# A change to a kernel

A Trainium2 kernel in raw Bass. Each change is traced through the code before it is run; then its result is given, and at the end why.

## The inputs

From the reference program:

~~~python
kernel_name = 'mk_adj_preln_d2_adj_r2_fb5e5c'
~~~

The reference program's inputs, by name, type and shape:

~~~text
x: float32 [128, 64, 256]
adj: float32 [64, 64]
L0_gnn_Wq: float32 [256, 256]
L0_gnn_Wk: float32 [256, 256]
L0_gnn_Wv: float32 [256, 256]
L1_gnn_w3_w: float32 [256, 512]
L1_gnn_w3_b: float32 [256]
L1_gnn_u3_w: float32 [256, 256]
L1_gnn_u3_b: float32 [256]
L1_gnn_w4_w: float32 [256, 512]
L1_gnn_w4_b: float32 [256]
L1_gnn_w5_w: float32 [256, 512]
L1_gnn_w5_b: float32 [256]
L1_gnn_u5_w: float32 [256, 256]
L1_gnn_u5_b: float32 [256]
~~~

## The kernel

This version passes the check below. Parts that the changes do not touch are left out, as marked.

~~~python
import concourse.bass as bass
from concourse import mybir
from collections import namedtuple
from contextlib import ExitStack
Use = namedtuple("Use", "n prev own")
BY_DVE_SEM, BY_ACT_SEM = 0, 1
def gated_graph_kernel(nc, x, adj, adj_t, wq, wk, wv_t, w3_t, b3, u3_t, bu3, w4_t, b4, w5_t, b5,
                       u5_t, bu5, out):
    f32 = mybir.dt.float32
    f32r = mybir.dt.float32r
    ALU = mybir.AluOpType
    ACT = mybir.ActivationFunctionType
    P = 128
    B, N, D = x.shape
    C = D // P
    Q = 4
    T = Q * P
# ... lines 18 to 28 stand in the diff
                 "norm Y", "adj 5", "adj 0"]
    FEA_END = ["adj 1", "adj 2", "adj 3", "adj 4"]
    BY_ACT = ("step 1", "step 2", "step 3", "step 4")
    def tok_use(names, at, i, n0, act0):
        n, act = n0 + at, act0 + sum(name in BY_ACT for name in names[:at])
        by_act = (BY_ACT_SEM, i * len(BY_ACT), act)
        by_dve = (BY_DVE_SEM, i * (len(TOK_ROUND) - len(BY_ACT)), n - act)
# ... lines 36 to 42 left out
    def use_in_round(name, i):
        if name in TOK_ROUND:
            return tok_use(TOK_ROUND, TOK_ROUND.index(name), i, len(TOK_START), 0)
        return i * len(FEA_ROUND) + (len(FEA_START) + FEA_ROUND.index(name))
# ... lines 47 to 51 left out
    with ctx:
        def sb(name, shape, dt=f32):
            return ctx.enter_context(nc.sbuf_tensor(name, shape, dt))
        def sem(name):
            return ctx.enter_context(nc.semaphore(name))
# ... lines 57 to 59 left out
        adjT = sb("adjT", [P, P])
        mask = sb("mask", [P, Q, P])
# ... lines 62 to 67 left out
        b_z = sb("b_z", [P, C])
        b_c = sb("b_c", [P, C])
# ... lines 70 to 75 stand in the diff
        a_hi = [sb(f"a_hi{s}", [P, C, T], f32r) for s in range(2)]
        a_lo = [sb(f"a_lo{s}", [P, C, T], f32r) for s in range(2)]
        o_s = [sb(f"o_s{s}", [P, Q, D]) for s in range(2)]
# ... lines 79 to 81 left out
        c_s = sb("c_s", [P, C, T])
        d_s = sb("d_s", [P, C, T])
        rh = sb("rh", [P, C, T])
# ... lines 85 to 101 stand in the diff
        vare = [sb(f"vare{n}", [P, Q]) for n in range(2)]
        rstd = [sb(f"rstd{n}", [P, Q]) for n in range(2)]
        shift = [sb(f"shift{n}", [P, Q]) for n in range(2)]
# ... lines 105 to 113 left out
        gate = ctx.enter_context(nc.psum_tensor("gate", [P, C, T], f32))
        cand = ctx.enter_context(nc.psum_tensor("cand", [P, C, T], f32))
# ... lines 116 to 123 stand in the diff
        const_zero, const_ready = sem("const_zero"), sem("const_ready")
        sum3_ready = sem("sum3_ready")
        m_full, w_sum, w_hi_ready, w_lo_ready, bias_ready = (
            sem("m_full"), sem("w_sum"), sem("w_hi_ready"), sem("w_lo_ready"), sem("bias_ready"))
        tok_full, fea_full, fea_taken = sem("tok_full"), sem("fea_full"), sem("fea_taken")
        tok_taken = [sem("tok_taken_dve"), sem("tok_taken_act")]
        r_full, z_full, c_full = sem("r_full"), sem("z_full"), sem("c_full")
        r_ready, z_ready, c_ready = sem("r_ready"), sem("z_ready"), sem("c_ready")
        rh_ready, rh_hi_ready, rh_lo_ready = sem("rh_ready"), sem("rh_hi_ready"), sem("rh_lo_ready")
        diff_ready, prod_ready, upd_ready = sem("diff_ready"), sem("prod_ready"), sem("upd_ready")
        h_hi_ready, a_hi_ready = sem("h_hi_ready"), sem("a_hi_ready")
        h_lo_ready = sem("h_lo_ready")
        h_new_ready = sem("h_new_ready")
        resid_ready = sem("resid_ready")
        bn_ready = [sem("bn_ready0"), sem("bn_ready1")]
        mv_ready = [sem("mv_ready0"), sem("mv_ready1")]
        vare_ready = [sem("vare_ready0"), sem("vare_ready1")]
# ... lines 141 to 149 stand in the diff
        block = ctx.enter_context(nc.Block())
        def graph_pair(q):
            return slice(q * P, (q + 1) * P)
        @block.sync
        def _(sp):
            def load_x(g, s):
                sp.dma_start(x_s[s][:], x_g[g]).then_inc(x_in[s], 16)
# ... lines 157 to 162 stand in the diff
            sp.dma_start(raw["q"].rearrange("p (c n) -> p c n", c=C),
                         wq.rearrange("(c p) n -> p c n", p=P)).then_inc(attn_w_in, 16)
            sp.dma_start(raw["k"].rearrange("p (c n) -> p c n", c=C),
# ... lines 166 to 169 left out
            sp.wait_ge(const_zero, 1)
            for e in range(2):
                part = slice(e * N, (e + 1) * N)
                sp.dma_start(adjT[part, part], adj_t).then_inc(adj_in, 16)
                for q in range(Q):
                    sp.dma_start(mask[part, q, part], adj).then_inc(adj_in, 16)
            for name, src in (("w4", w4_t), ("w3", w3_t), ("w5", w5_t)):
                sp.dma_start(raw[name][:].rearrange("p a (c n) -> p (a c) n", n=D),
                             src.rearrange("(c p) n -> p c n", p=P)).then_inc(gate_w_in, 16)
            for name, src in (("u3", u3_t), ("u5", u5_t)):
                sp.dma_start(raw[name].rearrange("p (c n) -> p c n", c=C),
                             src.rearrange("(c p) n -> p c n", p=P)).then_inc(gate_w_in, 16)
            for n, src in enumerate((b3, bu3, b4, b5, bu5)):
                sp.dma_start(b_in[:, n, :], src).then_inc(bias_in, 16)
            with sp.Fori(0, PAIRS - 1) as i:
# ... lines 185 to 191 stand in the diff
            for s in range(2):
                sp.wait_ge(stored[s], 16 * PAIRS + 16)
        @block.gpsimd
        def _(pool):
            nc.gpsimd.memset(adjT[:], 0.0)
            nc.gpsimd.memset(mask[:], 0.0).then_inc(const_zero, 1)
# ... lines 198 to 206 left out
            def inverse_norm(n):
                pool.wait_ge(fea_taken, 2 * n + 2)
# ... lines 209 to 235 left out
        def _(pe):
# ... lines 237 to 243 left out
            def linear(dst, n, o, hi, lo, start, stop):
                for c in range(C):
                    last = product(dst, weight(n, c, o), (hi[:, c, :], lo[:, c, :]),
# ... lines 247 to 253 left out
            def tok_done(n):
                which, count = n.own
                pe.wait_ge(tok_taken[which], 2 * count + 2)
            def fea_wait(n, b):
                if isinstance(n, int) and n == 0:
                    return
                pe.wait_ge(fea_taken, 2 * n + (b - 1))
            def transpose_hx(g, n):
                pe.wait_ge(hx_ready, Q * (g + 1))
                for c in range(C):
                    tok_wait(n, c)
# ... lines 265 to 273 stand in the diff
            def values(g, n):
                for b in range(2):
                    tok_wait(n, b)
                    for q in range(HQ * b, HQ * b + HQ):
                        for c in range(C):
# ... lines 279 to 295 stand in the diff
                fea_wait(n_fea, 1)
                for q in range(Q):
                    last = nc.tensor.matmul(fea[:, 1, q:q + 1], sq[:, q, :], ones[:], start=True, stop=True)
                last.then_inc(fea_full, 2)
            def weighted_sum(g, n_tok, n_v):
                pe.wait_ge(S_hi_ready, g + 1)
                pe.wait_ge(S_lo_ready, g + 1)
                pe.wait_ge(v_hi_ready, 2 * g + 2)
                tok_done(n_v)
                for b in range(2):
                    tok_wait(n_tok, b)
                    for q in range(HQ * b, HQ * b + HQ):
                        last = product(tok[:, q, :], (S_hi[:, q, :], S_lo[:, q, :]),
                                       (v_hi[:, q, :], v_lo[:, q, :]), True, True)
                    last.then_inc(tok_full, 1)
            def transpose_state(w, o, n):
                pe.wait_ge(upd_ready, 2 * w)
                for b in range(2):
                    tok_wait(n, b)
                    for q in range(HQ * b, HQ * b + HQ):
# ... lines 316 to 326 stand in the diff
                    tok_wait(n, c)
                    for q in range(Q):
                        last = nc.tensor.transpose(tokT[:, c, graph_pair(q)], h0[s][:, q, c * P:(c + 1) * P], ident[:])
                    last.then_inc(tok_full, 1)
            def reset_gate(w, s, n_a):
                pe.wait_ge(h_hi_ready, 2 * w + 2)
# ... lines 333 to 337 left out
                pe.wait_ge(fea_taken, 2 * n_a + 2)
# ... lines 339 to 358 left out
                for o in range(C):
                    linear(cand[:, o, :], "u5", o, rh_hi, rh_lo, False, True).then_inc(c_full, 1)
# ... lines 361 to 367 stand in the diff
                    tok_done(use("step 1"))
                    adjacency(0, t_s, use("adj 1"))
# ... lines 370 to 382 stand in the diff
                    adjacency(0, t_s, use("adj 2"))
# ... lines 384 to 391 stand in the diff
                elif k == 3:
                    if attention:
                        weighted_sum(2 * i + 2, use("sum X"), use("v X"))
                    pe.wait_ge(h_lo_ready, 8 * i + 4)
                    reset_gate(w, s, use("adj 2"))
                    transpose_state(w, o, use("step 3"))
                    update_gate(w, s)
                    tok_done(use("step 3"))
# ... lines 400 to 410 stand in the diff
                    transpose_state(w, o, use("step 4"))
                    update_gate(w, s)
                    tok_done(use("step 4"))
                    adjacency(0, t_s, use("adj 4"))
# ... lines 415 to 422 stand in the diff
                elif k == 5:
                    if attention:
                        weighted_sum(2 * i + 3, use("sum Y"), use("v Y"))
                    pe.wait_ge(h_lo_ready, 8 * i + 8)
                    reset_gate(w, s, use("adj 4"))
                    transpose_state(w, o, use("final 5"))
# ... lines 429 to 450 stand in the diff
                for e in range(C):
                    last = nc.tensor.matmul(gate[:, 0, c * D:(c + 1) * D], raw["q"][:, e * D + c * P:e * D + (c + 1) * P],
                                            raw["k"][:, e * D:(e + 1) * D], start=e == 0, stop=e == C - 1)
            last.then_inc(m_full, 1)
            pe.wait_ge(const_ready, 1)
            n = use_in_start
            transpose_hx(0, n("split x 0"))
            pe.wait_ge(w_lo_ready, 1)
# ... lines 459 to 471 stand in the diff
            adjacency(1, h0[0], n("adj first"))
            pe.wait_ge(w_lo_ready, 4)
            norms(1, n("norm 1"))
# ... lines 475 to 479 left out
            pe.wait_ge(h0_ready, 2 * Q)
            transpose_new(1, 1, n("new 0"))
# ... lines 482 to 487 stand in the diff
                window(i + 1, 0, lambda name: use_in_round(name, i))
            for k in (1, 2, 3, 4):
# ... lines 490 to 493 left out
        def _(act):
            def copy(dst, src):
                return nc.scalar.activation(dst, src, ACT.Copy)
            def tok_wait(n, b):
                act.wait_ge(tok_full, 2 * n.n + (b + 1))
            def fea_wait(n, b):
                act.wait_ge(fea_full, 2 * n + (b + 1))
# ... lines 501 to 529 stand in the diff
                for c in range(C):
                    act.wait_ge(upd_ready, 2 * w + (c - 1))
                    copy(h_hi[o][:, c, :], h[o][:, c, :]).then_inc(h_hi_ready, 1)
            def take_tok(n):
                for b in range(2):
                    tok_wait(n, b)
                    copy(t_s[:, HQ * b:HQ * b + HQ, :], tok[:, HQ * b:HQ * b + HQ, :]).then_inc(tok_taken[BY_ACT_SEM], 1)
# ... lines 537 to 546 stand in the diff
                    nc.scalar.activation(r_s[:, c, :], gate[:, c, :], ACT.Sigmoid,
                                         bias=b_r[:, c:c + 1]).then_inc(r_ready, 1)
            def split_rh(w):
                for c in range(C):
                    act.wait_ge(rh_ready, 2 * w + (c + 1))
                    copy(rh_hi[:, c, :], rh[:, c, :]).then_inc(rh_hi_ready, 1)
            def update_sigmoid(w):
                if not (isinstance(w, int) and w == 0):
                    act.wait_ge(upd_ready, 2 * w)
                for c in range(C):
                    act.wait_ge(z_full, 2 * w + (c + 1))
                    nc.scalar.activation(z_s[:, c, :], gate[:, c, :], ACT.Sigmoid,
                                         bias=b_z[:, c:c + 1]).then_inc(z_ready, 1)
            def candidate_tanh(w):
                for c in range(C):
                    act.wait_ge(c_full, 2 * w + (c + 1))
                    nc.scalar.activation(c_s[:, c, :], cand[:, c, :], ACT.Tanh,
                                         bias=b_c[:, c:c + 1]).then_inc(c_ready, 1)
            def window(i, k, use, attention=True, new=True):
                w, s, o = 6 * i + k, k % 2, 1 - k % 2
                if k == 1:
                    split_state(w, o)
                    reset_sigmoid(w)
                    take_tok(use("step 1"))
# ... lines 571 to 645 stand in the diff
            nc.scalar.activation(fence[:, 3:4], ones[:], ACT.Sigmoid)
# ... lines 647 to 670 stand in the diff
            act.wait_ge(bias_ready, 3)
            split_weight(3, "w5", sum5)
            split_weight(0, "u5", raw["u5"])
            reset_sigmoid(0)
# ... lines 675 to 681 stand in the diff
            with act.Fori(0, PAIRS - 1) as i:
                for k in (1, 2, 3, 4, 5):
# ... lines 684 to 689 left out
        def _(dve):
            def sub(dst, a, b):
                return nc.vector.tensor_tensor(dst, a, b, ALU.subtract)
            def tok_wait(n, b):
                dve.wait_ge(tok_full, 2 * n.n + (b + 1))
            def fea_wait(n, b):
                dve.wait_ge(fea_full, 2 * n + (b + 1))
# ... lines 697 to 700 left out
            def statistics(n, g, s, at):
# ... lines 702 to 705 left out
                for q in range(Q):
                    nc.vector.bn_stats(bn[n][:, q, :], x_s[s][:, q, :]).then_inc(bn_ready[n], 1)
# ... lines 708 to 713 left out
                nc.vector.tensor_scalar(vare[n][:], mv[n][:, :, 1], EPS, None, ALU.add).then_inc(vare_ready[n], 1)
            def shifts(n, g):
# ... lines 716 to 743 stand in the diff
            def take_norm(n):
                fea_wait(n, 1)
                nc.vector.tensor_copy(norm2[:], fea[:, 1, 0:Q]).then_inc(fea_taken, 2)
            def add_attention(g, s, n):
                dve.wait_ge(rnorm_ready, g + 1)
                for q in range(Q):
                    tok_wait(n, q // HQ)
                    last = nc.vector.scalar_tensor_tensor(x_s[s][:, q, :], tok[:, q, :], rnorm[:, q:q + 1],
                                                          x_s[s][:, q, :], ALU.mult, ALU.add)
                    if q % HQ == HQ - 1:
                        last.then_inc(tok_taken[BY_DVE_SEM], 1)
            def split_state(w, o):
                for c in range(C):
                    dve.wait_ge(h_hi_ready, 2 * w + (c + 3))
                    sub(h_lo[o][:, c, :], h[o][:, c, :], h_hi[o][:, c, :]).then_inc(h_lo_ready, 1)
# ... lines 759 to 765 stand in the diff
                    sub(h_lo[s][:, c, :], tokT[:, c, :], h_hi[s][:, c, :]).then_inc(tok_taken[BY_DVE_SEM], 1)
            def add_resid(g, s, n, stores):
                dve.wait_ge(resid_ready, g + 1)
                dve.wait_ge(stored[s], stores * 16 + 16)
                for b in range(2):
                    part = slice(HQ * b, HQ * b + HQ)
                    tok_wait(n, b)
                    nc.vector.tensor_tensor(o_s[s][:, part, :], tok[:, part, :], resid[s][:, part, :],
                                            ALU.add).then_inc(tok_taken[BY_DVE_SEM], 1)
            def update(w, o):
                for c in range(C):
                    dve.wait_ge(c_ready, 2 * w + (c - 1))
                    sub(d_s[:, c, :], c_s[:, c, :], h[o][:, c, :]).then_inc(diff_ready, 1)
                for c in range(C):
                    dve.wait_ge(z_ready, 2 * w + (c - 1))
                    dve.wait_ge(diff_ready, 2 * w + (c - 1))
                    nc.vector.tensor_tensor(d_s[:, c, :], z_s[:, c, :], d_s[:, c, :], ALU.mult).then_inc(prod_ready, 1)
# ... lines 783 to 785 left out
            def reset_state(w, s):
                for c in range(C):
                    dve.wait_ge(r_ready, 2 * w + (c + 1))
                    nc.vector.tensor_tensor(rh[:, c, :], r_s[:, c, :], h[s][:, c, :], ALU.mult).then_inc(rh_ready, 1)
            def split_rh(w):
                for c in range(C):
                    dve.wait_ge(rh_hi_ready, 2 * w + (c + 1))
                    sub(rh_lo[:, c, :], rh[:, c, :], rh_hi[:, c, :]).then_inc(rh_lo_ready, 1)
            def window(i, k, use, attention=True, new=True):
                w, s, o = 6 * i + k, k % 2, 1 - k % 2
                if k == 1:
                    update(w, o)
                    split_state(w, o)
                    dve.wait_ge(h_new_ready, 4 * i + 4)
# ... lines 800 to 802 left out
                    if attention:
                        shifts(0, 2 * i + 2)
# ... lines 805 to 826 stand in the diff
                    update(w, o)
                    if attention:
# ... lines 829 to 833 left out
                    if attention:
                        statistics(1, 2 * i + 2, 0, use("sum X"))
# ... lines 836 to 856 stand in the diff
                        take_norm(use("norm Y"))
# ... lines 858 to 860 left out
                    add_resid(2 * i, 0, use("final 5"), i)
# ... lines 862 to 870 stand in the diff
                    if new:
                        split_a(w + 1, o, 1)
                else:
                    update(w, o)
                    add_resid(2 * i - 1, 1, use("final 0"), i - 1)
# ... lines 876 to 899 stand in the diff
            add_attention(0, 0, n("sum 0"))
# ... lines 901 to 915 stand in the diff
            nc.vector.tensor_tensor(sum5, raw["w5"][:, 0, :], raw["w5"][:, 1, :], ALU.add).then_inc(w_sum, 1)
            dve.wait_ge(bias_in, 16 * 5)
            for dst, (m1, m2) in ((b_r, (2, 1)), (b_z, (0, 1)), (b_c, (3, 4))):
                nc.vector.tensor_tensor(dst[:], b_in[:, m1, :], b_in[:, m2, :], ALU.add).then_inc(bias_ready, 1)
# ... lines 920 to 926 left out
            dve.wait_ge(h_new_ready, 2)
# ... lines 928 to 934 stand in the diff
                for k in (1, 2, 3, 4, 5):
                    window(i, k, lambda name: use_in_round(name, i))
# ... lines 937 to 966 left out
~~~

## The check

Each version is built for the chip and then run in the instruction-level simulator with its race detector on. The run must end, and the outputs must be finite and agree with the reference within bounds. A version can fail by a data race, a semaphore race, a deadlock, NaN or inf, wrong values, a read of memory that it has not written, or a refusal by the build. The simulator fills memory that was never written with NaN and refuses most reads of bytes that still belong to an earlier tile. The race detector takes semaphore waits and drains, with what follows from them, as order. Queue order serves between TensorE's matmuls and transposes, except in the row-tile case below; on another engine it does not order a compute instruction's write after an earlier compute instruction's read, whatever the distance. It also counts as data races, when nothing orders them, two engines on one PSUM bank and 32-partition quadrant, reads included; two matmuls from different row tiles of one tiling mode into one bank and quadrant; and two Pool instructions in which different Q7 cores both read or both write the same 16 partitions, the cores being counted from each operand's start partition. A wait on an engine's compute instruction covers its earlier compute instructions. Most reads of SBUF or PSUM bytes last written under another tensor's name are refused, padding included.

## Change 1, to the kernel above

~~~diff
--- before.py
+++ after.py
@@ -18,11 +18,12 @@
     G = B * N // T
     PAIRS = G // 2
     EPS = 1e-5
+    K = 32
+    BL = P // K
     x_g = x.rearrange("b n d -> (b n) d").rearrange("(g q p) d -> g p q d", q=Q, p=P)
     out_g = out.rearrange("b n d -> (b n) d").rearrange("(g q p) d -> g p q d", q=Q, p=P)
     TOK_START = ["split x 0", "v 0", "split x 1", "sum 0", "v 1", "new first", "sum 1", "new 0"]
-    TOK_ROUND = ["step 1", "split x X", "step 2", "v X", "sum X", "step 3", "split x Y", "step 4", "v Y",
-                 "sum Y", "final 5", "new 5", "final 0", "new 0"]
+    TOK_ROUND = ["step 1", "step 2", "v X", "sum X", "step 3", "step 4", "v Y", "sum Y", "final 5", "final 0"]
     TOK_END = ["step 1", "step 2", "step 3", "step 4", "final 5", "final 0"]
     FEA_START = ["q 0", "rel 0", "norm 0", "q 1", "rel 1", "adj first", "norm 1", "adj 0"]
     FEA_ROUND = ["adj 1", "q X", "adj 2", "rel X", "norm X", "adj 3", "q Y", "adj 4", "rel Y",
@@ -70,6 +71,7 @@
         x_s = [sb(f"x_s{s}", [P, Q, D]) for s in range(2)]
         resid = [sb(f"resid{s}", [P, Q, D]) for s in range(2)]
         h0 = [sb(f"h0{s}", [P, Q, D]) for s in range(2)]
+        h0_back = sb("h0_back", [P, BL, K, Q, C])
         h = [sb(f"h{s}", [P, C, T]) for s in range(2)]
         h_hi = [sb(f"h_hi{s}", [P, C, T], f32r) for s in range(2)]
         h_lo = [sb(f"h_lo{s}", [P, C, T], f32r) for s in range(2)]
@@ -85,17 +87,16 @@
         rh_hi = sb("rh_hi", [P, C, T], f32r)
         rh_lo = sb("rh_lo", [P, C, T], f32r)
         hx = sb("hx", [P, Q, D])
+        hx_back = sb("hx_back", [P, BL, Q, C, K])
+        hxT = sb("hxT", [P, C, T])
         hxT_hi = sb("hxT_hi", [P, C, T], f32r)
         hxT_lo = sb("hxT_lo", [P, C, T], f32r)
-        q_s = sb("q_s", [P, 2, C, T], f32r)
-        q_hi, q_lo = q_s[:, 0, :, :], q_s[:, 1, :, :]
+        q_s = sb("q_s", [P, C, T])
         v_hi = sb("v_hi", [P, Q, D], f32r)
         v_lo = sb("v_lo", [P, Q, D], f32r)
         S = sb("S", [P, Q, P])
         S_hi = sb("S_hi", [P, Q, P], f32r)
         S_lo = sb("S_lo", [P, Q, P], f32r)
-        S_sum = sb("S_sum", [P, Q, P])
-        S_aside = sb("S_aside", [P, Q, P])
         sq = sb("sq", [P, Q, P])
         bn = [sb(f"bn{n}", [P, Q, 6]) for n in range(2)]
         mv = [sb(f"mv{n}", [P, Q, 2]) for n in range(2)]
@@ -116,8 +117,13 @@
         tok = ctx.enter_context(nc.psum_tensor("tok", [P, Q, D], f32))
         fea = ctx.enter_context(nc.psum_tensor("fea", [P, C, T], f32))
         tokT = tok[:].rearrange("p (c a) d -> p c (a d)", c=C)
-        feaA = fea[:].rearrange("p c (a h n) -> p (c a) h n", h=2, n=P)
+        feaS = fea[:, 0, :].rearrange("p (q n) -> p q n", n=P)
         HQ = Q // 2
+        hx_trip = nc.dram_tensor("hx_trip", (G, P, Q * D), f32, kind="Internal").ap()
+        h0_trip = nc.dram_tensor("h0_trip", (G, P, Q * D), f32, kind="Internal").ap()
+        hx_b = hx[:].rearrange("p q d -> p (q d)").rearrange("p (b q c f) -> p c b f q", b=BL, q=Q, c=C)
+        h0_m = [t[:].rearrange("p q d -> p (q d)").rearrange("p (m q c) -> p m q c", q=Q, c=C) for t in h0]
+        h0_b = [t.rearrange("p (b f) q c -> p c b f q", b=BL) for t in h0_m]
         attn_w_in, adj_in, gate_w_in, bias_in = sem("attn_w_in"), sem("adj_in"), sem("gate_w_in"), sem("bias_in")
         x_in = [sem("x_in0"), sem("x_in1")]
         stored = [sem("stored0"), sem("stored1")]
@@ -141,9 +147,11 @@
         rstd_ready = [sem("rstd_ready0"), sem("rstd_ready1")]
         shift_ready = [sem("shift_ready0"), sem("shift_ready1")]
         hx_ready, h0_ready = sem("hx_ready"), sem("h0_ready")
-        hxT_hi_ready, q_hi_ready, v_hi_ready = sem("hxT_hi_ready"), sem("q_hi_ready"), sem("v_hi_ready")
-        S_aside_ready, S_ready, S_hi_ready, S_lo_ready = (
-            sem("S_aside_ready"), sem("S_ready"), sem("S_hi_ready"), sem("S_lo_ready"))
+        hxT_hi_ready, v_hi_ready = sem("hxT_hi_ready"), sem("v_hi_ready")
+        hx_out, hx_in, hxT_turned, hxT_lo_ready = sem("hx_out"), sem("hx_in"), sem("hxT_turned"), sem("hxT_lo_ready")
+        hxT_copied = sem("hxT_copied")
+        h0_out, h0_in, h_lo_new = sem("h0_out"), sem("h0_in"), sem("h_lo_new")
+        S_hi_ready, S_lo_ready = sem("S_hi_ready"), sem("S_lo_ready")
         sq_ready = sem("sq_ready")
         rnorm_ready = sem("rnorm_ready")
         fence_done = [sem(f"fence_done{n}") for n in range(3)]
@@ -157,6 +165,22 @@
             def store(g, s, n_final):
                 sp.wait_ge(tok_taken[n_final.own[0]], 2 * n_final.own[1] + 2)
                 sp.dma_start(out_g[g], o_s[s][:]).then_inc(stored[s], 16)
+            def blocks_back(back, trip, done):
+                for b in range(BL):
+                    sp.dma_start(back[b * K:(b + 1) * K].rearrange("t a x y z -> t a (x y z)"),
+                                 trip.rearrange("(a t) (b x) -> b t a x", t=K, b=BL)[b]).then_inc(done, 16)
+            def turn_hx(g):
+                sp.wait_ge(hx_ready, Q * (g + 1))
+                sp.dma_start(hx_trip[g], hx[:].rearrange("p q d -> p (q d)")).then_inc(hx_out, 16)
+                sp.wait_ge(hxT_hi_ready, 2 * g)
+                sp.wait_ge(hx_out, 16 * (g - 1))
+                blocks_back(hx_back, hx_trip[g], hx_in)
+            def turn_h0(g, s):
+                sp.wait_ge(h0_ready, Q * (g + 1))
+                sp.dma_start(h0_trip[g], h0[s][:].rearrange("p q d -> p (q d)")).then_inc(h0_out, 16)
+                sp.wait_ge(h_new_ready, 2 * g)
+                sp.wait_ge(h0_out, 16 * (g - 1))
+                blocks_back(h0_back, h0_trip[g], h0_in)
             for s in range(2):
                 sp.sem_inc(stored[s], 16)
             load_x(0, 0)
@@ -185,7 +209,11 @@
                 for s in range(2):
                     sp.wait_ge(resid_ready, 2 * i + (s + 1))
                     load_x(2 * i + 2 + s, s)
+                turn_hx(2 * i + 2)
+                turn_hx(2 * i + 3)
+                turn_h0(2 * i + 2, 0)
                 store(2 * i, 0, use_in_round("final 5", i))
+                turn_h0(2 * i + 3, 1)
                 store(2 * i + 1, 1, use_in_round("final 0", i))
             store(G - 2, 0, use_in_end("final 5"))
             store(G - 1, 1, use_in_end("final 0"))
@@ -265,9 +293,12 @@
                     for q in range(Q):
                         last = nc.tensor.transpose(tokT[:, c, graph_pair(q)], hx[:, q, c * P:(c + 1) * P], ident[:])
                     last.then_inc(tok_full, 1)
-            def queries(g, n, n_hx):
+            def queries(g, n, n_hx=None):
                 pe.wait_ge(hxT_hi_ready, 2 * g + 2)
-                tok_done(n_hx)
+                if n_hx is not None:
+                    tok_done(n_hx)
+                else:
+                    pe.wait_ge(hxT_lo_ready, 2 * g - 2)
                 for c in range(C):
                     fea_wait(n, c)
                     linear(fea[:, c, :], "m", c, hxT_hi, hxT_lo, True, True).then_inc(fea_full, 1)
@@ -279,17 +310,14 @@
                             last = product(tok[:, q, :], (hxT_hi[:, c, graph_pair(q)], hxT_lo[:, c, graph_pair(q)]),
                                            (W_hi["v"][:, c, :], W_lo["v"][:, c, :]), c == 0, c == C - 1)
                     last.then_inc(tok_full, 1)
-            def scores(g, n, n_q):
-                pe.wait_ge(q_hi_ready, 2 * g + 2)
+            def scores(n, n_q):
                 pe.wait_ge(fea_taken, 2 * n_q + 2)
                 fea_wait(n, 0)
                 fea_wait(n, 1)
                 for q in range(Q):
                     for c in range(C):
-                        nc.tensor.matmul(feaA[:, q, :, :], hxT_hi[:, c, graph_pair(q)], q_s[:, :, c, graph_pair(q)],
-                                         start=c == 0, stop=False, skip_group_check=True)
-                        last = nc.tensor.matmul(feaA[:, q, 0, :], hxT_lo[:, c, graph_pair(q)], q_hi[:, c, graph_pair(q)],
-                                                start=False, stop=c == C - 1, skip_group_check=True)
+                        last = nc.tensor.matmul(feaS[:, q, :], hxT[:, c, graph_pair(q)], q_s[:, c, graph_pair(q)],
+                                                start=c == 0, stop=c == C - 1)
                 last.then_inc(fea_full, 2)
             def norms(g, n_fea):
                 pe.wait_ge(sq_ready, g + 1)
@@ -316,11 +344,11 @@
                         for c in range(C):
                             last = nc.tensor.transpose(tok[:, q, c * P:(c + 1) * P], h[o][:, c, graph_pair(q)], ident[:])
                     last.then_inc(tok_full, 1)
-            def adjacency(c, src, n):
+            def adjacency(c, src, n, in_blocks=False):
                 fea_wait(n, c)
                 for q in range(Q):
-                    last = nc.tensor.matmul(fea[:, c, graph_pair(q)], src[:, q, c * P:(c + 1) * P], adjT[:],
-                                            start=True, stop=True)
+                    state = src[:, :, q, c] if in_blocks else src[:, q, c * P:(c + 1) * P]
+                    last = nc.tensor.matmul(fea[:, c, graph_pair(q)], state, adjT[:], start=True, stop=True)
                 last.then_inc(fea_full, 1)
             def transpose_new(g, s, n):
                 for c in range(C):
@@ -361,7 +389,7 @@
             def window(i, k, use, attention=True, new=True):
                 w, s, o = 6 * i + k, k % 2, 1 - k % 2
                 if k == 1:
-                    tok_done(use_in_round("new 0", i - 1))
+                    pe.wait_ge(h_lo_new, 4 * i + 4)
                     reset_gate(w, s, use_in_round("adj 0", i - 1))
                     transpose_state(w, o, use("step 1"))
                     update_gate(w, s)
@@ -370,13 +398,9 @@
                     candidate_a(w, s)
                     adjacency(1, t_s, use("adj 1"))
                     candidate_rh(w, s)
-                    if attention:
-                        transpose_hx(2 * i + 2, use("split x X"))
                 elif k == 2:
                     pe.wait_ge(h_lo_ready, 8 * i + 2)
                     reset_gate(w, s, use("adj 1"))
-                    if attention:
-                        queries(2 * i + 2, use("q X"), use("split x X"))
                     transpose_state(w, o, use("step 2"))
                     update_gate(w, s)
                     tok_done(use("step 2"))
@@ -384,8 +408,9 @@
                     adjacency(1, t_s, use("adj 2"))
                     candidate_a(w, s)
                     if attention:
-                        scores(2 * i + 2, use("rel X"), use("q X"))
+                        queries(2 * i + 2, use("q X"))
                         values(2 * i + 2, use("v X"))
+                        scores(use("rel X"), use("q X"))
                     candidate_rh(w, s)
                     if attention:
                         norms(2 * i + 2, use("norm X"))
@@ -400,11 +425,7 @@
                     adjacency(0, t_s, use("adj 3"))
                     adjacency(1, t_s, use("adj 3"))
                     candidate_a(w, s)
-                    if attention:
-                        transpose_hx(2 * i + 3, use("split x Y"))
                     candidate_rh(w, s)
-                    if attention:
-                        queries(2 * i + 3, use("q Y"), use("split x Y"))
                 elif k == 4:
                     pe.wait_ge(h_lo_ready, 8 * i + 6)
                     reset_gate(w, s, use("adj 3"))
@@ -415,8 +436,9 @@
                     adjacency(1, t_s, use("adj 4"))
                     candidate_a(w, s)
                     if attention:
-                        scores(2 * i + 3, use("rel Y"), use("q Y"))
+                        queries(2 * i + 3, use("q Y"))
                         values(2 * i + 3, use("v Y"))
+                        scores(use("rel Y"), use("q Y"))
                     candidate_rh(w, s)
                     if attention:
                         norms(2 * i + 3, use("norm Y"))
@@ -429,22 +451,20 @@
                     update_gate(w, s)
                     if new:
                         pe.wait_ge(h0_ready, Q * (2 * i + 3))
-                        transpose_new(2 * i + 2, o, use("new 5"))
-                        adjacency(0, h0[o], use("adj 5"))
+                        adjacency(0, h0_m[o], use("adj 5"), in_blocks=True)
                     candidate_a(w, s)
                     if new:
-                        adjacency(1, h0[o], use("adj 5"))
+                        adjacency(1, h0_m[o], use("adj 5"), in_blocks=True)
                     candidate_rh(w, s)
                 else:
-                    tok_done(use("new 5"))
+                    pe.wait_ge(h_lo_new, 4 * i + 2)
                     reset_gate(w, s, use("adj 5"))
                     transpose_state(w, o, use("final 0"))
                     update_gate(w, s)
                     pe.wait_ge(h0_ready, Q * (2 * i + 2))
-                    transpose_new(2 * i + 1, o, use("new 0"))
-                    adjacency(0, h0[o], use("adj 0"))
+                    adjacency(0, h0_m[o], use("adj 0"), in_blocks=True)
                     candidate_a(w, s)
-                    adjacency(1, h0[o], use("adj 0"))
+                    adjacency(1, h0_m[o], use("adj 0"), in_blocks=True)
                     candidate_rh(w, s)
             pe.wait_ge(attn_w_in, 48)
             for c in range(C):
@@ -459,13 +479,13 @@
             queries(0, n("q 0"), n("split x 0"))
             pe.wait_ge(w_lo_ready, 2)
             values(0, n("v 0"))
-            scores(0, n("rel 0"), n("q 0"))
+            scores(n("rel 0"), n("q 0"))
             transpose_hx(1, n("split x 1"))
             norms(0, n("norm 0"))
             weighted_sum(0, n("sum 0"), n("v 0"))
             queries(1, n("q 1"), n("split x 1"))
             values(1, n("v 1"))
-            scores(1, n("rel 1"), n("q 1"))
+            scores(n("rel 1"), n("q 1"))
             pe.wait_ge(h0_ready, Q)
             transpose_new(0, 0, n("new first"))
             adjacency(0, h0[0], n("adj first"))
@@ -482,6 +502,7 @@
             adjacency(0, h0[1], n("adj 0"))
             candidate_rh(0, 0)
             adjacency(1, h0[1], n("adj 0"))
+            tok_done(n("new 0"))
             with pe.Fori(0, PAIRS - 1) as i:
                 for k in (1, 2, 3, 4, 5):
                     window(i, k, lambda name: use_in_round(name, i))
@@ -501,29 +522,32 @@
             def split_weight(n, name, src):
                 act.wait_ge(w_sum, n)
                 copy(W_hi[name][:].rearrange("p c n -> p (c n)"), src).then_inc(w_hi_ready, 1)
-            def normalise(n, g, s):
+            def normalise(n, g, s, in_blocks=False):
                 act.wait_ge(shift_ready[n], g + 1)
                 dst, done = (hx, hx_ready) if n == 0 else (h0[s], h0_ready)
+                dst_b = hx_b if n == 0 else h0_b[s]
                 for q in range(Q):
-                    nc.scalar.activation(dst[:, q, :], x_s[s][:, q, :], ACT.Relu, bias=shift[n][:, q:q + 1],
+                    out, src = dst[:, q, :], x_s[s][:, q, :]
+                    if in_blocks:
+                        out = dst_b[:, :, :, :, q]
+                        src = src.rearrange("p (c b f) -> p c b f", c=C, b=BL)
+                    nc.scalar.activation(out, src, ACT.Relu, bias=shift[n][:, q:q + 1],
                                          scale=rstd[n][:, q:q + 1]).then_inc(done, 1)
-            def split_hx(n):
+            def split_hx_start(n):
                 for c in range(C):
                     tok_wait(n, c)
+                    copy(hxT[:, c, :], tokT[:, c, :]).then_inc(hxT_copied, 1)
                     copy(hxT_hi[:, c, :], tokT[:, c, :]).then_inc(hxT_hi_ready, 1)
-            def split_q(n):
-                for c in range(C):
-                    fea_wait(n, c)
-                    copy(q_hi[:, c, :], fea[:, c, :]).then_inc(q_hi_ready, 1)
+            def split_hx(g):
+                for c in range(C):
+                    act.wait_ge(hxT_turned, 2 * g + (c - 3))
+                    copy(hxT_hi[:, c, :], hxT[:, c, :]).then_inc(hxT_hi_ready, 1)
             def split_v(n):
                 for b in range(2):
                     tok_wait(n, b)
                     copy(v_hi[:, HQ * b:HQ * b + HQ, :], tok[:, HQ * b:HQ * b + HQ, :]).then_inc(v_hi_ready, 1)
-            def take_S_aside(n):
-                fea_wait(n, 1)
-                copy(S_aside[:], feaA[:, :, 1, :]).then_inc(S_aside_ready, 1)
-            def split_S(g):
-                act.wait_ge(S_ready, g + 1)
+            def split_S(n):
+                act.wait_ge(fea_taken, 2 * n + 2)
                 copy(S_hi[:], S[:]).then_inc(S_hi_ready, 1)
                 nc.scalar.activation(sq[:], S[:], ACT.Square).then_inc(sq_ready, 1)
             def split_state(w, o):
@@ -537,10 +561,14 @@
             def split_a(s, c, n):
                 fea_wait(n, c)
                 copy(a_hi[s][:, c, :], fea[:, c, :]).then_inc(a_hi_ready, 1)
-            def split_new(s, n):
+            def split_new_start(s, n):
                 for c in range(C):
                     tok_wait(n, c)
                     copy(h_hi[s][:, c, :], tokT[:, c, :]).then_inc(h_hi_ready, 1)
+            def split_new(g, s):
+                for c in range(C):
+                    act.wait_ge(h_new_ready, 2 * g + (c + 1))
+                    copy(h_hi[s][:, c, :], h[s][:, c, :]).then_inc(h_hi_ready, 1)
             def reset_sigmoid(w):
                 for c in range(C):
                     act.wait_ge(r_full, 2 * w + (c + 1))
@@ -571,75 +599,70 @@
                     update_sigmoid(w)
                     split_rh(w)
                     if attention:
-                        normalise(0, 2 * i + 2, 0)
+                        normalise(0, 2 * i + 2, 0, in_blocks=True)
                     split_a(o, 0, use("adj 1"))
                     split_a(o, 1, use("adj 1"))
                     candidate_tanh(w)
-                    if attention:
-                        split_hx(use("split x X"))
                 elif k == 2:
                     split_state(w, o)
                     reset_sigmoid(w)
-                    if attention:
-                        split_q(use("q X"))
                     take_tok(use("step 2"))
-                    split_rh(w)
+                    if attention:
+                        split_hx(2 * i + 2)
+                    split_rh(w)
+                    update_sigmoid(w)
                     split_a(o, 0, use("adj 2"))
                     split_a(o, 1, use("adj 2"))
                     if attention:
-                        take_S_aside(use("rel X"))
-                        split_S(2 * i + 2)
                         split_v(use("v X"))
-                    update_sigmoid(w)
+                        split_S(use("rel X"))
                     candidate_tanh(w)
                 elif k == 3:
                     split_state(w, o)
                     reset_sigmoid(w)
                     take_tok(use("step 3"))
                     if attention:
-                        normalise(0, 2 * i + 3, 1)
+                        normalise(0, 2 * i + 3, 1, in_blocks=True)
                     split_rh(w)
                     split_a(o, 0, use("adj 3"))
                     update_sigmoid(w)
                     split_a(o, 1, use("adj 3"))
                     if attention:
-                        split_hx(use("split x Y"))
-                        normalise(1, 2 * i + 2, 0)
+                        normalise(1, 2 * i + 2, 0, in_blocks=True)
                     candidate_tanh(w)
                 elif k == 4:
-                    if attention:
-                        split_q(use("q Y"))
                     split_state(w, o)
                     reset_sigmoid(w)
                     take_tok(use("step 4"))
+                    if attention:
+                        split_hx(2 * i + 3)
                     split_rh(w)
                     update_sigmoid(w)
                     split_a(o, 0, use("adj 4"))
                     split_a(o, 1, use("adj 4"))
                     if attention:
-                        take_S_aside(use("rel Y"))
-                        split_S(2 * i + 3)
                         split_v(use("v Y"))
+                        split_S(use("rel Y"))
                     candidate_tanh(w)
                 elif k == 5:
                     reset_sigmoid(w)
                     split_rh(w)
                     if new:
-                        split_new(o, use("new 5"))
+                        split_new(2 * i + 2, o)
                     update_sigmoid(w)
                     if new:
                         split_a(o, 0, use("adj 5"))
                         split_a(o, 1, use("adj 5"))
                     candidate_tanh(w)
                     if attention:
-                        normalise(1, 2 * i + 3, 1)
+                        normalise(1, 2 * i + 3, 1, in_blocks=True)
                 else:
                     reset_sigmoid(w)
                     split_rh(w)
-                    split_new(o, use("new 0"))
                     update_sigmoid(w)
                     split_a(o, 0, use("adj 0"))
                     split_a(o, 1, use("adj 0"))
+                    split_new(2 * i + 1, o)
                     candidate_tanh(w)
             n = use_in_start
             act.wait_ge(const_zero, 2)
@@ -647,24 +670,20 @@
             normalise(0, 0, 0)
             act.wait_ge(m_full, 1)
             split_weight(0, "m", gate[:, 0, :])
-            split_hx(n("split x 0"))
+            split_hx_start(n("split x 0"))
             act.wait_ge(attn_w_in, 48)
             split_weight(0, "v", raw["v"])
-            split_q(n("q 0"))
             normalise(0, 1, 1)
             split_v(n("v 0"))
-            take_S_aside(n("rel 0"))
-            split_S(0)
-            split_hx(n("split x 1"))
+            split_S(n("rel 0"))
+            split_hx_start(n("split x 1"))
             act.wait_ge(gate_w_in, 16 * 5)
             split_weight(0, "u3", raw["u3"])
             split_weight(1, "w4", sum4)
-            split_q(n("q 1"))
             normalise(1, 0, 0)
             split_v(n("v 1"))
-            take_S_aside(n("rel 1"))
-            split_new(0, n("new first"))
-            split_S(1)
+            split_new_start(0, n("new first"))
+            split_S(n("rel 1"))
             split_a(0, 0, n("adj first"))
             split_a(0, 1, n("adj first"))
             split_weight(2, "wz", sumz)
@@ -675,7 +694,7 @@
             split_rh(0)
             normalise(1, 1, 1)
             update_sigmoid(0)
-            split_new(1, n("new 0"))
+            split_new_start(1, n("new 0"))
             split_a(1, 0, n("adj 0"))
             split_a(1, 1, n("adj 0"))
             candidate_tanh(0)
@@ -716,28 +735,35 @@
                 dve.wait_ge(rstd_ready[n], g + 1)
                 nc.vector.scalar_tensor_tensor(shift[n][:], mv[n][:, :, 0], -1.0, rstd[n][:],
                                                ALU.mult, ALU.mult).then_inc(shift_ready[n], 1)
-            def split_hx(g, n):
+            def split_hx_start(g, n):
                 for c in range(C):
                     tok_wait(n, c)
+                    dve.wait_ge(hxT_copied, 2 * g + (c + 1))
                     dve.wait_ge(hxT_hi_ready, 2 * g + (c + 1))
                     sub(hxT_lo[:, c, :], tokT[:, c, :], hxT_hi[:, c, :]).then_inc(tok_taken[BY_DVE_SEM], 1)
-            def split_q(g, n):
+            def turn(dst, back, c):
+                return nc.vector.transpose(dst[:, c, :].rearrange("p (q a t) -> p a q t", q=Q, a=BL), back)
+            def turn_hx(g):
+                dve.wait_ge(hx_in, 16 * BL * (g - 1))
+                for c in range(C):
+                    turn(hxT, hx_back[:, :, :, c, :], c).then_inc(hxT_turned, 1)
+            def split_hx(g):
+                for c in range(C):
+                    dve.wait_ge(hxT_hi_ready, 2 * g + (c + 1))
+                    sub(hxT_lo[:, c, :], hxT[:, c, :], hxT_hi[:, c, :]).then_inc(hxT_lo_ready, 1)
+            def take_q(n):
                 for c in range(C):
                     fea_wait(n, c)
-                    dve.wait_ge(q_hi_ready, 2 * g + (c + 1))
-                    sub(q_lo[:, c, :], fea[:, c, :], q_hi[:, c, :]).then_inc(fea_taken, 1)
+                    nc.vector.tensor_copy(q_s[:, c, :], fea[:, c, :]).then_inc(fea_taken, 1)
             def split_v(g, n):
                 for b in range(2):
                     part = slice(HQ * b, HQ * b + HQ)
                     tok_wait(n, b)
                     dve.wait_ge(v_hi_ready, 2 * g + (b + 1))
                     sub(v_lo[:, part, :], tok[:, part, :], v_hi[:, part, :]).then_inc(tok_taken[BY_DVE_SEM], 1)
-            def mask_scores(g, n):
+            def mask_scores(n):
                 fea_wait(n, 1)
-                dve.wait_ge(S_aside_ready, g + 1)
-                nc.vector.tensor_tensor(S_sum[:], feaA[:, :, 0, :], S_aside[:], ALU.add).then_inc(fea_taken, 2)
-                dve.wait_ge(fea_taken, 2 * n + 2)
-                nc.vector.tensor_tensor(S[:], S_sum[:], mask[:], ALU.mult).then_inc(S_ready, 1)
+                nc.vector.tensor_tensor(S[:], feaS, mask[:], ALU.mult).then_inc(fea_taken, 2)
             def split_S(g):
                 dve.wait_ge(S_hi_ready, g + 1)
                 sub(S_lo[:], S[:], S_hi[:]).then_inc(S_lo_ready, 1)
@@ -759,7 +785,15 @@
             def split_a(v, s, c):
                 dve.wait_ge(a_hi_ready, 2 * v + (c + 1))
                 sub(a_lo[s][:, c, :], fea[:, c, :], a_hi[s][:, c, :]).then_inc(fea_taken, 1)
-            def take_new(v, s, n):
+            def turn_h0(g, s):
+                dve.wait_ge(h0_in, 16 * BL * (g - 1))
+                for c in range(C):
+                    turn(h[s], h0_back[:, :, :, :, c].rearrange("p a f q -> p a q f"), c).then_inc(h_new_ready, 1)
+            def split_new(v, s):
+                for c in range(C):
+                    dve.wait_ge(h_hi_ready, 2 * v + (c + 1))
+                    sub(h_lo[s][:, c, :], h[s][:, c, :], h_hi[s][:, c, :]).then_inc(h_lo_new, 1)
+            def take_new_start(v, s, n):
                 for c in range(C):
                     dve.wait_ge(h_hi_ready, 2 * v + (c + 1))
                     nc.vector.tensor_copy(h[s][:, c, :], tokT[:, c, :]).then_inc(h_new_ready, 1)
@@ -805,22 +839,23 @@
                     split_rh(w)
                     split_a(w + 1, o, 0)
                     split_a(w + 1, o, 1)
-                    if attention:
-                        split_hx(2 * i + 2, use("split x X"))
                 elif k == 2:
                     update(w, o)
-                    if attention:
-                        split_q(2 * i + 2, use("q X"))
                     split_state(w, o)
+                    if attention:
+                        turn_hx(2 * i + 2)
                     reset_state(w, s)
+                    if attention:
+                        split_hx(2 * i + 2)
                     split_rh(w)
                     split_a(w + 1, o, 0)
                     split_a(w + 1, o, 1)
                     if attention:
-                        mask_scores(2 * i + 2, use("rel X"))
-                        split_S(2 * i + 2)
+                        take_q(use("q X"))
                         statistics(0, 2 * i + 3, 1, i + 2)
                         split_v(2 * i + 2, use("v X"))
+                        mask_scores(use("rel X"))
+                        split_S(2 * i + 2)
                 elif k == 3:
                     if attention:
                         take_norm(use("norm X"))
@@ -836,21 +871,23 @@
                     split_a(w + 1, o, 0)
                     split_a(w + 1, o, 1)
                     if attention:
-                        split_hx(2 * i + 3, use("split x Y"))
                         shifts(1, 2 * i + 2)
                 elif k == 4:
                     update(w, o)
-                    if attention:
-                        split_q(2 * i + 3, use("q Y"))
+                    split_state(w, o)
+                    if attention:
+                        turn_hx(2 * i + 3)
                     reset_state(w, s)
-                    split_rh(w)
-                    split_state(w, o)
+                    if attention:
+                        split_hx(2 * i + 3)
+                    split_rh(w)
                     split_a(w + 1, o, 0)
                     split_a(w + 1, o, 1)
                     if attention:
-                        mask_scores(2 * i + 3, use("rel Y"))
+                        take_q(use("q Y"))
+                        split_v(2 * i + 3, use("v Y"))
+                        mask_scores(use("rel Y"))
                         split_S(2 * i + 3)
-                        split_v(2 * i + 3, use("v Y"))
                 elif k == 5:
                     update(w, o)
                     if attention:
@@ -862,9 +899,10 @@
                     if attention:
                         statistics(1, 2 * i + 3, 1, use("sum Y"))
                     if new:
-                        take_new(w + 1, o, use("new 5"))
+                        turn_h0(2 * i + 2, o)
                     split_rh(w)
                     if new:
+                        split_new(w + 1, o)
                         split_a(w + 1, o, 0)
                     if attention:
                         shifts(1, 2 * i + 3)
@@ -876,24 +914,26 @@
                     dve.wait_ge(h_new_ready, 4 * i + 2)
                     reset_state(w, s)
                     split_rh(w)
-                    take_new(w + 1, o, use("new 0"))
                     split_a(w + 1, o, 0)
                     split_a(w + 1, o, 1)
+                    turn_h0(2 * i + 1, o)
+                    split_new(w + 1, o)
             n = use_in_start
+            dve.sem_inc(h_lo_new, 4)
             statistics(0, 0, 0, 1)
             shifts(0, 0)
             dve.wait_ge(m_full, 1)
             split_weight(1, "m", gate[:, 0, :])
-            split_hx(0, n("split x 0"))
+            split_hx_start(0, n("split x 0"))
             split_weight(2, "v", raw["v"])
             statistics(0, 1, 1, 1)
             shifts(0, 1)
-            split_q(0, n("q 0"))
+            take_q(n("q 0"))
             split_v(0, n("v 0"))
             dve.wait_ge(adj_in, 16 * 2 * (1 + Q))
-            mask_scores(0, n("rel 0"))
+            mask_scores(n("rel 0"))
             split_S(0)
-            split_hx(1, n("split x 1"))
+            split_hx_start(1, n("split x 1"))
             take_norm(n("norm 0"))
             dve.wait_ge(gate_w_in, 16 * 5)
             nc.vector.tensor_tensor(sum4, raw["w4"][:, 0, :], raw["w4"][:, 1, :], ALU.add).then_inc(w_sum, 1)
@@ -901,15 +941,15 @@
             statistics(1, 0, 0, n("sum 0"))
             split_weight(3, "u3", raw["u3"])
             shifts(1, 0)
-            split_q(1, n("q 1"))
+            take_q(n("q 1"))
             split_weight(4, "w4", sum4)
             nc.vector.tensor_tensor(sumz, raw["w3"][:, 0, :], raw["w3"][:, 1, :], ALU.add).then_inc(sum3_ready, 1)
             dve.wait_ge(w_sum, 1)
             dve.wait_ge(sum3_ready, 1)
             sub(sumz, sumz, sum4).then_inc(w_sum, 1)
             split_v(1, n("v 1"))
-            mask_scores(1, n("rel 1"))
-            take_new(0, 0, n("new first"))
+            mask_scores(n("rel 1"))
+            take_new_start(0, 0, n("new first"))
             split_S(1)
             split_a(0, 0, 0)
             split_a(0, 0, 1)
@@ -928,7 +968,7 @@
             reset_state(0, 0)
             shifts(1, 1)
             split_rh(0)
-            take_new(1, 1, n("new 0"))
+            take_new_start(1, 1, n("new 0"))
             split_a(1, 1, 0)
             split_a(1, 1, 1)
             with dve.Fori(0, PAIRS - 1) as i:
~~~

### Trace

1. The diff in order, no judgement yet.
 - Constants: adds `K = 32`, `BL = 4`. `TOK_ROUND` loses "split x X/Y", "new 5", "new 0" (14 names to 10). `FEA_START` and `FEA_ROUND` are context lines.
 - SBUF: adds `h0_back`, `hx_back`, `hxT`; halves `q_s` (now plain f32); drops `S_sum`, `S_aside`.
 - PSUM view: `feaS` is `fea[:, 0, :]`, replacing the two-bank `feaA`. Adds DRAM `hx_trip`, `h0_trip` and the block views.
 - Semaphores: adds `hx_out/in`, `hxT_turned`, `hxT_lo_ready`, `hxT_copied`, `h0_out/in`, `h_lo_new`; drops `q_hi_ready`, `S_aside_ready`, `S_ready`.
 - SP: `blocks_back`, `turn_hx`, `turn_h0`, called in the loop.
 - PE: `queries`, `scores`, `adjacency` altered. In window 2 `queries` moves from before `transpose_state` to after `candidate_a`; the Y one moves from window 3 to window 4. `transpose_hx` and `transpose_new` leave the loop.
 - ACT: `normalise` in blocks, `split_hx`, `split_new`, `split_S` reworked and moved.
 - DVE: `turn`, `turn_hx`, `turn_h0`, `take_q`, `mask_scores`, `split_new`; `take_q` goes after both `split_a` of windows 2 and 4.

2. Layout of the round trip. The printed rearranges give Q*D = 1024 with C = 2, D = 256. `hx_b` flat index is b*256 + q*64 + c*32 + f, and the source is feature c*128 + b*32 + f. `blocks_back` puts token a*32+t, block b on partition b*32+t. Dim 0 alone steps partitions on the SBUF side, since each b is its own DMA. The VectorE transpose works on 32x32 blocks, by the Trainium skill's page on VectorE, so f lands on partition b*32+f and t becomes the column. `turn` writes q*128 + a*32 + t, which is what `graph_pair(q)` reads. For h0 the flat index is m*8 + q*2 + c, and `src[:, :, q, c]` reads features c-major only if `normalise` stores m = b*32+f under c: it does, through `h0_b`. The values are right.

3. Round-trip counts. g = 2: the out wait is `16 * (g - 1)` = 16 after one DMA. The in wait is 16*4*1 = 64 after four DMAs. All increments are awaited in full before the next group. `wait_ge(hxT_hi_ready, 2 * g)` = 4, met by the two start splits. These close.

4. Is `S` protected now that `S_ready` is gone? `mask_scores` ends with `.then_inc(fea_taken, 2)`, and ACT does `act.wait_ge(fea_taken, 2 * n + 2)`. The overwrite of `S` waits on `fea_full` from `scores`, which PE issues after the previous group's `norms` (waited `sq_ready`) and `weighted_sum` (waited `S_hi_ready`, `S_lo_ready`). It closes on those waits.

5. Start-up `hxT`. ACT writes it and increments `hxT_copied`, then DVE waits for that before subtracting. The second ACT write follows `tok_wait` on "split x 1", which PE issues after `scores(0)`. `take_q(1)` overwrites `q_s` after a `fea_full` that comes later than `scores(0)`. No race there.

6. `h_lo_new`: `dve.sem_inc(h_lo_new, 4)`. Window 1 at i=0 waits 4; window (1, 0) waits 6 after two increments; window 1 at i=1 waits 8. The counts fit.

7. Space. The additions are 3 x 4 KiB, the removals 4 + 2 + 2 KiB, so growth is 4 KiB per partition. The weights' allocation is left out, so the total cannot be formed.

8. Does the new place of `queries` agree with the number of its `fea` use? In the loop `use_in_round` gives i*12 + 8 + index. `FEA_ROUND` still reads `["adj 1", "q X", "adj 2", "rel X", "norm X", ...`. At i=0: adj 1 = 8, q X = 9, adj 2 = 10, rel X = 11.

9. `fea_taken` before the loop: eight start uses (q 0, rel 0, norm 0, q 1, rel 1, adj first, norm 1, adj 0), each adding 2, gives 16. Window 1 takes adj 1 through two `split_a` increments: 18.

10. PE in window 2, i=0. The order is `reset_gate(w, s, use("adj 1"))`, waiting fea_taken >= 18: met. Then come `transpose_state`, `update_gate`, `tok_done(use("step 2"))` and `adjacency(0, t_s, use("adj 2"))`. That last call runs `fea_wait(10, 0)`, which is `pe.wait_ge(fea_taken, 2 * n + (b - 1))` = 19.

11. Who can bring `fea_taken` from 18 to 19? The printed increments of it are all on DVE: `split_a`, `take_q`, `mask_scores`, `take_norm`. DVE window 2 issues `split_a(w + 1, o, 0)` first, and that waits `a_hi_ready`. ACT raises it in `split_a(o, 0, use("adj 2"))` after `fea_wait` for `fea_full >= 2*10 + 1 = 21`. `fea_full` stands at 18 after adj 1, and its next increment is the very `adjacency` PE is blocked before.

12. Could `take_q(use("q X"))` supply it? It stands after both `split_a` on DVE, and it waits `fea_full >= 19`, which PE would raise only in `queries`, issued after the two `adjacency` calls and `candidate_a`. So PE waits for 19 while DVE waits on ACT, and ACT waits on PE. In the order before the change, PE ran `queries` ahead of `adjacency(0, t_s, use("adj 2"))` and DVE took q X ahead of `split_a`, which fitted the list. The change moved the code and left the list.

13. Does the same hold for Y? `FEA_ROUND` has "adj 3", "q Y", "adj 4", while PE window 4 runs adj 4 before `queries(2 * i + 3, use("q Y"))`. It is the same mismatch, never reached.

14. Can a race come before the stall? ACT's block write of `hx` for g=2 follows its `tok_wait` on "split x 1", after PE's last read of `hx`. DVE `turn_hx(2)` overwrites `hxT` after its earlier wait on rel 1, the last PE reader. ACT `split_hx(2)` waits `hxT_turned >= 1`, which follows that same DVE wait. `hx_back` has no earlier reader. Nothing earlier is found.

15. Weighing. The cycle in the first trip's window 2 is met on every schedule: PE needs `fea_taken` 19, the count rests at 18, and its producer needs a `fea_full` that PE has not issued. Space and the strided transpose operands remain only unseen risks at build. The forecast is a deadlock.

Verdict before the run: it deadlocks (chance of passing: 2 in 100).

### Result

The version deadlocked.

~~~text
DeadlockException: Deadlock detected!
simulate(): machine quiescent with 43 timeline(s) still parked — deadlock:
  core 0 I-136: parked on SemWait { wait: SyncWait { sync_type: semaphore, id: 148, ant_name: Some("hx_ready"), wait_mode: sem_ge_reg, wait_value: None, wait_reg: Some("SP_tmp_133") }, receive_overhead_ns: 0 }
  core 0 I-2316: parked on SemWait { wait: SyncWait { sync_type: semaphore, id: 117, ant_name: Some("fea_full"), wait_mode: sem_ge_reg, wait_value: None, wait_reg: Some("Activation_tmp_2313") }, receive_overhead_ns: 8 }
  core 0 I-254: parked on SemWait { wait: SyncWait { sync_type: semaphore, id: 142, ant_name: Some("vare_ready0"), wait_mode: sem_ge_reg, wait_value: None, wait_reg: Some("Pool_tmp_251") }, receive_overhead_ns: 35 }
  core 0 I-3075: parked on SemWait { wait: SyncWait { sync_type: semaphore, id: 134, ant_name: Some("a_hi_ready"), wait_mode: sem_ge_reg, wait_value: None, wait_reg: Some("DVE_tmp_3072") }, receive_overhead_ns: 7 }
  core 0 I-838: parked on SemWait { wait: SyncWait { sync_type: semaphore, id: 118, ant_name: Some("fea_taken"), wait_mode: sem_ge_reg, wait_value: None, wait_reg: Some("PE_tmp_835") }, receive_overhead_ns: 29 }
[cut]
~~~

## Trying a fix

Steps 10 to 12 found it: I-838 is PE on `fea_taken`, I-2316 ACT on `fea_full`, I-3075 DVE on `a_hi_ready`. Wait values print as None and the message is cut. `FEA_ROUND` must follow the new issue order, for q Y too.

~~~diff
--- before.py
+++ after.py
@@ -27,5 +27,5 @@
     TOK_END = ["step 1", "step 2", "step 3", "step 4", "final 5", "final 0"]
     FEA_START = ["q 0", "rel 0", "norm 0", "q 1", "rel 1", "adj first", "norm 1", "adj 0"]
-    FEA_ROUND = ["adj 1", "q X", "adj 2", "rel X", "norm X", "adj 3", "q Y", "adj 4", "rel Y",
+    FEA_ROUND = ["adj 1", "adj 2", "q X", "rel X", "norm X", "adj 3", "adj 4", "q Y", "rel Y",
                  "norm Y", "adj 5", "adj 0"]
     FEA_END = ["adj 1", "adj 2", "adj 3", "adj 4"]
~~~

With adj 2 = 9, PE waits for `fea_taken` 17 and 18, which stand. The two `split_a` bring 20, q X = 10 waits for 19 and 20, and `scores` waits for the 22 that `take_q` supplies. Window 4 follows the same pattern; rel and norm keep their numbers. The round-trip counts and buffer reuse also close on recounting. What remains is a race or wrong values in the later windows, which the stall hid, and the left-out Pool lines. Chance of passing: 80 in 100.

The patched version passed the check.

The pass confirms that the new order of `FEA_ROUND` cures the deadlock and that no later window hid a second fault that the check finds; it was not run on a chip. The patch adds no wait, gives up no part of the change and mends "q Y" with "q X". The "q Y" half was not tested alone, and the failing run never reached it.

## Why change 1 failed

The code's own counting decides the case: a use number is a position in `FEA_ROUND`, and the waits on `fea_full` and `fea_taken` hold only if the list follows the order in which PE issues the uses and their takers free them. Before the change, PE ran `queries` and DVE ran `split_q` ahead of adj 2, as listed. A chip would hang too: the Trainium skill's page on hangs lists an unsatisfiable set of semaphore waits as a cause (not run).

The trace in hindsight. One clause of step 12 is false: `fea_full` would reach 19 at the first increment of `adjacency(0, t_s, use("adj 2"))`, as step 11 itself implies, and not only in `queries`. The cycle stands all the same, since PE is blocked before that call. Steps 8 to 11 hold and decided the case with the rest of step 12.

The failing run already settles the doubts of steps 7 and 15 about space and the transpose operands, since the program was built and simulated. Step 4 takes the group 1 `weighted_sum` at the start as issued before the loop. That call is among left-out lines, though `TOK_START` lists "sum 1". Step 9's count of 16 likewise includes `take_norm` for "norm 1", whose start call is not printed.

To carry over. When a change moves the producer or taker of a shared buffer whose semaphore counts come from a list of names, compare the list with each engine's new program order. Compute the waits of the moved use and of every use that it has passed: here the wait that never ended is that of adj 2, which now stands before the moved `queries`.
